# A change to a kernel

A Trainium2 kernel in raw Bass. Each change is traced through the code before it is run; then its result is given, and at the end why.

## The inputs

The reference program's inputs, by name, type and shape:

~~~text
x: float32 [16, 512, 128]
adj: int32 [16, 512, 512]
L0_gnn_Wqkv: float32 [384, 128]
L0_gnn_bqkv: float32 [384]
L0_gnn_Wo: float32 [128, 128]
L0_gnn_bo: float32 [128]
L0_gnn_ln1_g: float32 [128]
L0_gnn_ln1_b: float32 [128]
L0_gnn_W1: float32 [512, 128]
L0_gnn_b1: float32 [512]
L0_gnn_W2: float32 [128, 512]
L0_gnn_b2: float32 [128]
L0_gnn_ln2_g: float32 [128]
L0_gnn_ln2_b: float32 [128]
L1_gnn_adj: float32 [1]
L1_gnn_weight: float32 [4, 128, 128]
L1_gnn_bias: float32 [128]
L2_gnn_W: float32 [128, 128]
L2_gnn_a: float32 [256, 1]
L3_gnn_W: float32 [128, 128]
L3_gnn_b: float32 [128]
L3_gnn_a: float32 [4, 64]
~~~

## The kernel

This version passes the check below. Parts that the changes do not touch are left out, as marked.

~~~python
import numpy as np
import concourse.bass as bass
from concourse import mybir
from contextlib import ExitStack
B, N, D = 16, 512, 128
P = 128
C = N // P
H0, DH = 8, 16
G0 = 2
DFF = 512
F = DFF // P
R = 4
H3, DC = 4, 32
EPS = 1e-5
ALPHA = 0.2
NEG_INF = -9000000000000000.0
NEG_L0 = -1.0e30
BIG = 3.0e38
START = 1
SCALE = float(DH) ** -0.5
WORK = (["q", "k", "v", "ctx0", "ctx1", "ctxT", "wo", "x1T"] + [f"up{f}" for f in range(F)]
        + ["down", "y0T"] + [f"yw{c}" for c in range(C)] + ["rel", "relT", "y1T", "wh", "s2", "pv2", "y2T", "h3",
                                                           "s3", "pv3"])
TILES0 = [(0, h, c) for h in range(H0) for c in range(C)]
TILES2 = [(2, 0, c) for c in range(C)]
TILES3 = [(3, h, c) for h in range(H3) for c in range(C)]
TILES = TILES0 + TILES2 + TILES3
SCORES = TILES0 + [(2, 0)] + [(3, h) for h in range(H3)]
LN = 6
def build(nc, x, xT, adj, adjT, wqT, wkT, wvT, bq, bk, bv, woT, bo, w1T, b1, w2T, b2, ln1g, ln1b, ln2g, ln2b,
          rel_w, rel_b, w2g, w2gT, a2g, w3T, w3, b3c, b3r, a3, out):
    f32, bf16, i32 = mybir.dt.float32, mybir.dt.bfloat16, mybir.dt.int32
    ALU, ACT = mybir.AluOpType, mybir.ActivationFunctionType
    with ExitStack() as ctx:
        def sb(name, shape, dt=f32):
            return ctx.enter_context(nc.sbuf_tensor(name, shape, dt))
        def sem(name):
            return ctx.enter_context(nc.semaphore(name))
        def bank(name, shape=(P, 512)):
            return ctx.enter_context(nc.psum_tensor(name, list(shape), f32))
        wq_s, wk_s = sb("wq_s", [P, P]), sb("wk_s", [P, P])
        bq_s, bk_s = sb("bq_s", [P, 1]), sb("bk_s", [P, 1])
        wv_s, bv_s = sb("wv_s", [P, P]), sb("bv_s", [P, P])
# ... lines 44 to 52 left out
        LOADS = [(wq_s, wqT), (wk_s, wkT), (bq_s, bq), (bk_s, bk), (wv_s, wvT), (bv_s, bv), (wo_s, woT), (bo_s, bo),
                 (w1_s, w1T), (b1_s, b1), (w2_s, w2T), (b2_s, b2), (ln1g_s, ln1g), (ln1b_s, ln1b), (ln2g_s, ln2g),
                 (ln2b_s, ln2b), (relw_s, rel_w), (relb_s, rel_b), (w2g_s, w2g), (w2gT_s, w2gT), (a2_s, a2g),
                 (w3T_s, w3T), (w3_s, w3), (b3c_s, b3c), (b3r_s, b3r), (a3_s, a3)]
        ident = sb("ident", [P, P])
        offdiag = sb("offdiag", [P, C, 512], bf16)
        half_neg = sb("half_neg", [P, C])
        b3w = sb("b3w", [P, P])
        wa_s = sb("wa_s", [P, 2 + 2 * H3])
        wd_s = sb("wd_s", [P, 1 + H3, P])
        c3 = sb("c3", [P, 2 * H3])
        c3s = sb("c3s", [P, H3])
        xT_s, x_s = sb("xT_s", [P, 512]), sb("x_s", [P, C, P])
        adj_s, adjT_s = sb("adj_s", [P, C, 512], i32), sb("adjT_s", [P, C, 512], i32)
        bias0, bias2, bias3 = (sb(f"bias{k}", [P, C, 512], bf16) for k in (0, 2, 3))
        relT = sb("relT", [P, R, C, 512], bf16)
        qT, kT = sb("qT", [P, 512]), sb("kT", [P, 512])
        bqs = sb("bqs", [P, 1])
        head_rows = sb("head_rows", [P, H0])
        V = sb("V", [P, C * H0, 32])
        masked = sb("masked", [P, 2, 512])
        probs = sb("probs", [P, 2, 512])
        probsT_flat = sb("probsT", [P, 2 * 4 * C * 512])
        probsT = probsT_flat.rearrange("p (u h c i) -> p u h c i", u=2, h=4, c=C)
        leaky = sb("leaky", [P, 2, 512])
        aux = sb("aux", [P, 4, 512])
        targets_line = sb("targets_line", [P, 2, 512])
        qh = aux
        targets, line = aux[:, 0:2, :], aux[:, 2:4, :]
        negmax, den, rden = (sb(n, [P, len(TILES)]) for n in ("negmax", "den", "rden"))
        ctx_s = sb("ctx_s", [P, G0, 512])
        rden0 = sb("rden0", [P, G0, C, 4])
        ctxn, ctxnT = sb("ctxn", [P, C, H0, DH]), sb("ctxnT", [P, 512])
        waited = sb("waited", [P, 8])
        t_s, u_s = sb("t_s", [P, C, P]), sb("u_s", [P, C, P])
        stats, mv = sb("stats", [P, C, 6]), sb("mv", [P, C, 2])
        vare, rstd = sb("vare", [P, C]), sb("rstd", [P, C])
        x1, x1T, hT = sb("x1", [P, C, P]), sb("x1T", [P, 512]), sb("hT", [P, F, 512])
        y0T = y1T = y2T = x1T
        x2 = sb("x2", [P, C, P])
        y0 = sb("y0", [P, C, P])
        yrest = leaky
        ysplit = probsT_flat[:, C * 512:C * 512 + C * 3 * R * P // 2].bitcast(bf16)\
            .rearrange("p (c s n) -> p c s n", c=C, s=3)
        adjmax = ysplit[:, :, 0, :]
        relo = pv3_s = ctxnT
        y1 = sb("y1", [P, C, P])
        wh = sb("wh", [P, C, P])
        s_c = sb("s_c", [P, C, 1 + H3])
        y2 = sb("y2", [P, C, P])
        h3 = wh
        y3 = sb("y3", [P, C, P])
        scores = [bank(f"scores_ps{k}") for k in range(2)]
        tr = [bank(f"tr_ps{k}") for k in range(2)]
        acc = bank("acc_ps")
        work = [bank(f"work_ps{k}") for k in range(3)]
        weights_loaded = sem("weights_loaded")
        pool_const, dve_const, prep_ps, prep_sb = (sem(n) for n in ("pool_const", "dve_const", "prep_ps", "prep_sb"))
        xT_loaded, x_loaded, adj_loaded = sem("xT_loaded"), sem("x_loaded"), sem("adj_loaded")
        masks_ready, x_used = sem("masks_ready"), sem("x_used")
        qh_ready = sem("qh_ready")
        work_done = sem("work_done")
        work_out = [sem(f"work_out{k}") for k in range(3)]
        scores_done = sem("scores_done")
        d_copied = sem("d_copied")
        line_done = sem("line_done")
        masked_done = sem("masked_done")
# ... lines 120 to 128 left out
        STARTED = [masks_ready, x_used, *work_out, masked_done, exp_done, turned, probsT_act, probsT_dve, acc_out,
                   ylo, d_copied, y3_free]
        NT, NW = len(TILES), len(WORK)
        def uses(b, name):
            n = WORK.index(name)
            return work_out[n % 3], START + b * len(range(n % 3, NW, 3)) + n // 3
        def out_of(b, name):
            s, n = uses(b, name)
            return s, n + 1
        def before(b, total, n, slots=2):
            return START + b * total + max(n - slots + 1, 0)
        block = ctx.enter_context(nc.Block())
        def flat(t):
            return t.rearrange("p c d -> p (c d)")
        def chunks(t):
            return t.rearrange("p (c d) -> p c d", c=C)
        def each_chunk(row):
            return row[:].unsqueeze(1).broadcast_to([P, C, P])
        @block.sync
        def _(sp):
            for dst, src in LOADS:
                sp.dma_start(dst[:], src).then_inc(weights_loaded, 16)
            with sp.Fori(0, B) as b:
                sp.wait_ge(masks_ready, START + b)
                sp.dma_start(adj_s[:], adj[b].rearrange("(c p) j -> p c j", p=P)).then_inc(adj_loaded, 16)
                sp.dma_start(adjT_s[:], adjT[b].rearrange("(c p) j -> p c j", p=P)).then_inc(adj_loaded, 16)
                sp.wait_ge(x_used, START + b)
                sp.dma_start(xT_s[:], xT[b]).then_inc(xT_loaded, 16)
                sp.dma_start(x_s[:], x[b].rearrange("(c p) d -> p c d", p=P)).then_inc(x_loaded, 16)
            sp.wait_ge(masks_ready, START + B)
            sp.dma_start(adj_s[:], adj[0].rearrange("(c p) j -> p c j", p=P)).then_inc(adj_loaded, 16)
            sp.dma_start(adjT_s[:], adjT[0].rearrange("(c p) j -> p c j", p=P)).then_inc(adj_loaded, 16)
            sp.wait_ge(stored, B * 16)
        @block.gpsimd
        def _(pool):
            for s in STARTED:
                nc.gpsimd.sem_inc(s, START)
            nc.gpsimd.memset(ident[:], 0.0).then_inc(pool_const, 1)
            nc.gpsimd.memset(offdiag[:], NEG_L0).then_inc(pool_const, 1)
            nc.gpsimd.memset(half_neg[:], -0.5).then_inc(pool_const, 1)
            pool.wait_ge(pool_const, 3)
            nc.gpsimd.affine_select(out=ident[:], in_=ident[:], compare_op=ALU.not_equal, fill=1.0, base=0,
                                    pattern=[[-1, P]], channel_multiplier=1).then_inc(pool_const, 1)
            nc.gpsimd.affine_select(out=offdiag[:], in_=offdiag[:], compare_op=ALU.not_equal, fill=0.0, base=0,
                                    pattern=[[P, C], [-1, 512]], channel_multiplier=1).then_inc(pool_const, 1)
            nc.gpsimd.memset(head_rows[:], 1.0).then_inc(pool_const, 1)
            pool.wait_ge(pool_const, 6)
            nc.gpsimd.affine_select(out=head_rows[:], in_=head_rows[:], compare_op=ALU.is_ge, fill=0.0, base=0,
                                    pattern=[[-DH, H0]], channel_multiplier=1).then_inc(pool_const, 1)
            pool.wait_ge(pool_const, 7)
            nc.gpsimd.affine_select(out=head_rows[:], in_=head_rows[:], compare_op=ALU.is_ge, fill=0.0, base=DH - 1,
                                    pattern=[[DH, H0]], channel_multiplier=-1).then_inc(pool_const, 1)
            pool.wait_ge(pool_const, 8)
            def heads(b):
                pool.wait_ge(*out_of(b, "q"))
                for h in range(H0):
                    if h >= 4:
                        pool.wait_ge(scores_done, b * len(SCORES) + C * (h - 3))
                    nc.gpsimd.tensor_tensor(qh[:, h % 4, :], qT[:], head_rows[:, h:h + 1].broadcast_to([P, 512]),
                                            ALU.mult).then_inc(qh_ready, 1)
            def power(b, n):
                pool.wait_ge(ln_var, b * LN + n + 1)
                nc.gpsimd.tensor_tensor(rstd[:], vare[:], half_neg[:], ALU.pow).then_inc(ln_rstd, 1)
            def lines(b, tiles, first, bias):
                pool.wait_ge(masks_ready, START + b + 1)
                for t, (layer, h, c) in enumerate(tiles):
                    n = SCORES.index((layer, h)) - len(TILES0)
                    pool.wait_ge(d_copied, START + b * (1 + H3) + n + 1)
                    pool.wait_ge(masked_done, START + b * NT + first + max(t - 1, 0))
                    nc.gpsimd.tensor_tensor(line[:, t % 2, :], targets_line[:, n % 2, :], bias[:, c, :], ALU.add)\
                        .then_inc(line_done, 1)
            def layers(b):
                for n in range(4):
                    power(b, n)
                lines(b, TILES2, len(TILES0), bias2)
                power(b, 4)
                lines(b, TILES3, len(TILES0) + C, bias3)
                power(b, 5)
            def store(b):
                pool.wait_ge(ln_out, b * LN + LN)
                pool.dma_start(out[b].rearrange("(c p) d -> p c d", p=P), y3[:]).then_inc(stored, 16)
            heads(0)
            with pool.Fori(0, B - 1) as b:
                layers(b)
                store(b)
                heads(b + 1)
                pool.wait_ge(stored, b * 16 + 16)
                nc.gpsimd.sem_inc(y3_free, 1)
            layers(B - 1)
            store(B - 1)
        @block.tensor
        def _(pe):
            pe.wait_ge(weights_loaded, 16 * len(LOADS))
            pe.wait_ge(dve_const, 3)
            pe.wait_ge(pool_const, 5)
            nc.tensor.matmul(work[0][:, 0:2], w2gT_s[:], a2_s[:], start=True, stop=True)
            nc.tensor.matmul(work[0][:, 2:2 + 2 * H3], w3_s[:], a3_s[:], start=True, stop=True)
            nc.tensor.matmul(work[0][:, 16:16 + 2 * H3], b3w[:], a3_s[:], start=True, stop=True).then_inc(prep_ps, 1)
            pe.wait_ge(prep_sb, 1)
            with pe.Fori(0, B) as b:
                def begin(name):
                    pe.wait_ge(*uses(b, name))
                    return work[WORK.index(name) % 3]
                def transposes(name, src):
                    w = begin(name)
                    for c in range(C):
                        ins = nc.tensor.transpose(w[:, c * P:(c + 1) * P], src(c), ident[:])
                    ins.then_inc(work_done, 1)
                def project(name, xt, w_s):
                    w = begin(name)
                    for c in range(C):
                        ins = nc.tensor.matmul(w[:, c * P:(c + 1) * P], xt[:, c * P:(c + 1) * P], w_s,
                                               start=True, stop=True)
                    ins.then_inc(work_done, 1)
                def turn(t):
                    pe.wait_ge(exp_done, START + b * NT + t + 1)
                    pe.wait_ge((probsT_act, probsT_dve)[t % 2], START + b * (NT // 2) + t // 2)
                    for c in range(C):
                        ins = nc.tensor.transpose(tr[t % 2][:, c * P:(c + 1) * P],
                                                  probs[:, t % 2, c * P:(c + 1) * P], ident[:])
                    ins.then_inc(turned, 1)
                def probsT_full(tiles):
                    pe.wait_ge(probsT_act, START + b * (NT // 2) + tiles // 2)
                    pe.wait_ge(probsT_dve, START + b * (NT // 2) + tiles // 2)
                def pv(n, buf, tiles, value):
                    probsT_full(tiles)
                    pe.wait_ge(acc_out, START + b * 3 + n)
                    for c in range(C):
                        for h in range(4):
                            ins = nc.tensor.matmul(acc[32 * h:32 * h + 32, :], value(c, h), probsT[:, buf, h, c, :],
                                                   start=(c == 0), stop=(c == C - 1), tile_position=(0, 32 * h))
                    ins.then_inc(acc_done, 1)
                pe.wait_ge(xT_loaded, b * 16 + 16)
                for name, w_s in (("q", wq_s), ("k", wk_s)):
                    w = begin(name)
                    nc.tensor.matmul(w[:], w_s[:], xT_s[:], start=True, stop=True).then_inc(work_done, 1)
                project("v", xT_s, wv_s[:])
                for name in ("k", "v"):
                    pe.wait_ge(*out_of(b, name))
                n0 = len(TILES0)
                for t in range(n0 + 2):
                    if t < n0:
                        _l, h, c = TILES0[t]
                        if c == 0:
                            pe.wait_ge(qh_ready, b * H0 + h + 1)
                        pe.wait_ge(masked_done, before(b, NT, t))
                        nc.tensor.matmul(scores[t % 2][:], qh[:, h % 4, c * P:(c + 1) * P], kT[:],
                                         start=True, stop=True).then_inc(scores_done, 1)
                    if t >= 2:
                        turn(t - 2)
                    if t == n0 // 2 + 3:
                        pv(0, 0, n0 // 2, lambda c, h: V[:, c * H0 + h, :])
                pv(1, 1, n0, lambda c, h: V[:, c * H0 + 4 + h, :])
                for g in range(G0):
                    pe.wait_ge(acc_out, START + b * 3 + g + 1)
                    transposes(f"ctx{g}", lambda c: ctx_s[:, g, c * P:(c + 1) * P])
                pe.wait_ge(*out_of(b, "ctx0"))
                pe.wait_ge(*out_of(b, "ctx1"))
                transposes("ctxT", lambda c: ctxn[:, c, :, :].rearrange("p h d -> p (h d)"))
                pe.wait_ge(*out_of(b, "ctxT"))
                project("wo", ctxnT, wo_s[:])
                pe.wait_ge(ln_out, b * LN + 1)
                transposes("x1T", lambda c: x1[:, c, :])
                pe.wait_ge(*out_of(b, "x1T"))
                for f in range(F):
                    w = begin(f"up{f}")
                    nc.tensor.matmul(w[:], w1_s[:, f * P:(f + 1) * P], x1T[:], start=True, stop=True)\
                        .then_inc(work_done, 1)
                for f in range(F):
                    pe.wait_ge(*out_of(b, f"up{f}"))
                w = begin("down")
                for c in range(C):
                    for f in range(F):
                        ins = nc.tensor.matmul(w[:, c * P:(c + 1) * P], hT[:, f, c * P:(c + 1) * P], w2_s[:, f, :],
                                               start=(f == 0), stop=(f == F - 1))
                ins.then_inc(work_done, 1)
                pe.wait_ge(ln_out, b * LN + 3)
                transposes("y0T", lambda c: y0[:, c, :])
# ... lines 307 to 328 left out
                def attend(first, tiles, xt, s_name, wh_name, w_s, s_cols):
                    project(wh_name, xt, w_s)
                    w = begin(s_name)
                    k = s_cols.stop - s_cols.start
                    for c in range(C):
                        ins = nc.tensor.matmul(w[:, c * k:c * k + k], xt[:, c * P:(c + 1) * P], wa_s[:, s_cols],
                                               start=True, stop=True)
                    ins.then_inc(work_done, 1)
                    def targets_of(head):
                        n = SCORES.index(tiles[C * head][:2])
                        pe.wait_ge(masked_done, START + b * NT + n0)
                        pe.wait_ge(d_copied, START + b * (1 + H3) + max(n - n0 - 1, 0))
                        nc.tensor.matmul(scores[n % 2][:], wd_s[:, n - n0, :], xt[:], start=True,
                                         stop=True).then_inc(scores_done, 1)
                    targets_of(0)
                    for t in range(len(tiles) + 1):
                        if t % C == 0 and t + C < len(tiles):
                            targets_of(t // C + 1)
                        if t >= 1:
                            turn(first + t - 1)
# ... lines 349 to 355 left out
                for c in range(C):
                    for cj in range(C):
                        ins = nc.tensor.matmul(w[:, c * P:(c + 1) * P], probsT[:, 0, 0, cj, c * P:(c + 1) * P],
                                               wh[:, cj, :], start=(cj == 0), stop=(cj == C - 1))
                ins.then_inc(work_done, 1)
                pe.wait_ge(ln_out, b * LN + 5)
                transposes("y2T", lambda c: y2[:, c, :])
                pe.wait_ge(*out_of(b, "y2T"))
                attend(n0 + C, TILES3, y2T, "s3", "h3", w3T_s[:], slice(2, 2 + H3))
                pe.wait_ge(*out_of(b, "h3"))
                pv(2, 1, NT, lambda c, h: h3[:, c, h * DC:(h + 1) * DC])
                pe.wait_ge(acc_out, START + b * 3 + 3)
                transposes("pv3", lambda c: pv3_s[:, c * P:(c + 1) * P])
        @block.scalar
        def _(act):
            act.wait_ge(weights_loaded, 16 * len(LOADS))
            act.wait_ge(prep_sb, 1)
            with act.Fori(0, B) as b:
                def take(name):
                    n = WORK.index(name)
                    act.wait_ge(work_done, b * NW + n + 1)
                    return work[n % 3], work_out[n % 3]
                def copy(name, dst):
                    w, read = take(name)
                    nc.scalar.activation(dst, w[:], ACT.Copy).then_inc(read, 1)
                def exps(t):
                    act.wait_ge(masked_done, START + b * NT + t + 1)
                    act.wait_ge(turned, before(b, NT, t))
                    nc.scalar.activation(probs[:, t % 2, :], masked[:, t % 2, :], ACT.Exp, bias=negmax[:, t:t + 1],
                                         scale=-1.0, accum_out=den[:, t:t + 1]).then_inc(exp_done, 1)
                def evacuate(t, buf):
                    act.wait_ge(turned, START + b * NT + t + 1)
                    _l, h, c = TILES[t]
                    nc.scalar.activation(probsT[:, buf, h % 4, :, c * P:(c + 1) * P],
                                         tr[t % 2].rearrange("p (c i) -> p c i", c=C), ACT.Copy)\
                        .then_inc(probsT_act, 1)
                def sums(n, dst):
                    act.wait_ge(acc_done, b * 3 + n + 1)
                    nc.scalar.activation(dst, acc[:], ACT.Copy).then_inc(acc_out, 1)
                w, read = take("q")
                nc.scalar.activation(qT[:], w[:], ACT.Identity, bias=bqs[:], scale=SCALE).then_inc(read, 1)
                w, read = take("k")
                nc.scalar.activation(kT[:], w[:], ACT.Identity, bias=bk_s[:]).then_inc(read, 1)
                n0 = len(TILES0)
                for t in range(n0 + 2):
                    if t < n0:
                        exps(t)
                    if t >= 2 and t % 2 == 0:
                        evacuate(t - 2, (t - 2) // 16)
                    if t == n0 // 2 + 5:
                        sums(0, ctx_s[:, 0, :])
                sums(1, ctx_s[:, 1, :])
                copy("ctxT", ctxnT[:])
                copy("x1T", x1T[:])
                for f in range(F):
                    w, read = take(f"up{f}")
                    nc.scalar.activation(hT[:, f, :], w[:], ACT.Relu, bias=b1_s[:, f:f + 1]).then_inc(read, 1)
                copy("y0T", y0T[:])
                for c in range(C + 1):
                    if c < C:
                        act.wait_ge(work_done, b * NW + WORK.index(f"yw{c}") + 1)
                        nc.scalar.activation(ysplit[:, c, 0, :], work[WORK.index(f"yw{c}") % 3][:], ACT.Copy)\
                            .then_inc(yhi, 1)
                    if c >= 1:
                        act.wait_ge(*out_of(b, f"yw{c - 1}"))
                        nc.scalar.activation(ysplit[:, c - 1, 1, :], yrest[:, (c - 1) % 2, :], ACT.Copy)\
                            .then_inc(ymid, 1)
                w, read = take("rel")
                nc.scalar.activation(relo[:], w[:], ACT.Identity, bias=relb_s[:]).then_inc(read, 1)
                def attend(first, tiles, k0, buf):
                    def copy_targets(head):
                        n = SCORES.index(tiles[C * head][:2]) - n0
                        act.wait_ge(scores_done, b * len(SCORES) + n0 + n + 1)
                        act.wait_ge(masked_done, START + b * NT + n0 + C * max(n - 1, 0))
                        nc.scalar.activation(targets[:, n % 2, :], scores[n % 2][:], ACT.Copy)
                        nc.scalar.activation(targets_line[:, n % 2, :], scores[n % 2][:], ACT.Copy,
                                             scale=ALPHA / (1 - ALPHA))\
                            .then_inc(d_copied, 1)
                    copy_targets(0)
                    for t in range(len(tiles) + 1):
                        if t % C == 1 and t + C - 1 < len(tiles):
                            copy_targets(t // C + 1)
                        if t < len(tiles):
                            exps(first + t)
                        if t >= 1 and (t - 1) % 2 == 0:
                            evacuate(first + t - 1, buf)
                copy("y1T", y1T[:])
                copy("wh", wh[:])
                attend(n0, TILES2, 0, 0)
                copy("y2T", y2T[:])
                attend(n0 + C, TILES3, 1, 1)
                sums(2, pv3_s[:])
        @block.vector
        def _(dve):
            nc.vector.memset(V[:], 1.0).then_inc(dve_const, 1)
            dve.wait_ge(weights_loaded, 16 * len(LOADS))
            nc.vector.tensor_scalar(bqs[:], bq_s[:], SCALE, None, ALU.mult).then_inc(dve_const, 1)
            nc.vector.tensor_copy(b3w[:], b3c_s[:].broadcast_to([P, P])).then_inc(dve_const, 1)
            dve.wait_ge(prep_ps, 1)
            nc.vector.tensor_copy(wa_s[:], work[0][:, 0:2 + 2 * H3]).then_inc(dve_const, 1)
            nc.vector.tensor_copy(c3[:], work[0][:, 16:16 + 2 * H3]).then_inc(dve_const, 1)
            dve.wait_ge(dve_const, 5)
            nc.vector.tensor_copy(wd_s[:, 0, :], wa_s[:, 1:2].broadcast_to([P, P])).then_inc(dve_const, 1)
            for h in range(H3):
                k = 2 + H3 + h
                nc.vector.tensor_copy(wd_s[:, 1 + h, :], wa_s[:, k:k + 1].broadcast_to([P, P])).then_inc(dve_const, 1)
            nc.vector.tensor_tensor(c3s[:], c3[:, 0:H3], c3[:, H3:2 * H3], ALU.add).then_inc(prep_sb, 1)
            dve.wait_ge(prep_sb, 1)
            dve.wait_ge(pool_const, 5)
            dve.wait_ge(adj_loaded, 32)
            nc.vector.tensor_tensor(adjmax, adj_s[:], adjT_s[:], ALU.max).then_inc(dve_chain, 1)
            dve.wait_ge(dve_chain, 1)
            nc.vector.scalar_tensor_tensor(bias0[:], adjmax, 0.0, offdiag[:], ALU.is_le, ALU.mult)\
                .then_inc(dve_chain, 1)
            dve.wait_ge(dve_chain, 2)
            with dve.Fori(0, B) as b:
                nc.vector.sem_clear(dve_chain)
                chain = [0]
                def link(ins):
                    chain[0] += 1
                    ins.then_inc(dve_chain, 1)
                def linked():
                    dve.wait_ge(dve_chain, chain[0])
                def take(name):
                    n = WORK.index(name)
                    dve.wait_ge(work_done, b * NW + n + 1)
                    return work[n % 3], work_out[n % 3]
                def layernorm(n, src, dst, gain=None, shift=None):
                    linked()
                    for c in range(C):
                        link(nc.vector.bn_stats(stats[:, c, :], src[:, c, :]))
                    linked()
                    for c in range(C):
                        link(nc.vector.bn_aggr(mv[:, c, :], stats[:, c, :]))
                    linked()
                    nc.vector.tensor_scalar(vare[:], mv[:, :, 1], EPS, None, ALU.add).then_inc(ln_var, 1)
                    dve.wait_ge(ln_rstd, b * LN + n + 1)
                    if gain is None:
                        for c in range(C):
                            ins = nc.vector.tensor_scalar(dst[:, c, :], src[:, c, :], mv[:, c, 0:1], rstd[:, c:c + 1],
                                                          ALU.subtract, ALU.mult)
                            if c < C - 1:
                                link(ins)
                        ins.then_inc(ln_out, 1)
                    else:
                        for c in range(C):
                            link(nc.vector.tensor_scalar(dst[:, c, :], src[:, c, :], mv[:, c, 0:1], rstd[:, c:c + 1],
                                                         ALU.subtract, ALU.mult))
                        linked()
                        link(nc.vector.tensor_tensor(dst[:], dst[:], each_chunk(gain), ALU.mult))
                        linked()
                        nc.vector.tensor_tensor(dst[:], dst[:], each_chunk(shift), ALU.add).then_inc(ln_out, 1)
                w, read = take("v")
                nc.vector.tensor_tensor(V.rearrange("p (c h) k -> p c h k", c=C)[:, :, :, 0:DH],
                                        w.rearrange("p (c h d) -> p c h d", c=C, h=H0),
                                        bv_s.rearrange("p (h d) -> p h d", h=H0).unsqueeze(1)
                                        .broadcast_to([P, C, H0, DH]), ALU.add).then_inc(read, 1)
                linked()
                def mask(t, src, bias, scale=1.0):
                    nc.vector.tensor_tensor_reduce(out=masked[:, t % 2, :], in0=src, in1=bias, scale=-scale, scalar=BIG,
                                                   op0=ALU.add, op1=ALU.min, accum_out=negmax[:, t:t + 1])\
                        .then_inc(masked_done, 1)
                def evacuate(t, buf):
                    dve.wait_ge(turned, START + b * NT + t + 1)
                    _l, h, c = TILES[t]
                    nc.vector.tensor_copy(probsT[:, buf, h % 4, :, c * P:(c + 1) * P],
                                          tr[t % 2].rearrange("p (c i) -> p c i", c=C)).then_inc(probsT_dve, 1)
                def other_mask(k):
                    if k == 0:
                        link(nc.vector.tensor_scalar(bias2[:], adj_s[:], 0.0, NEG_INF, ALU.is_le, ALU.mult))
                    elif k == 1:
                        link(nc.vector.tensor_scalar(bias3[:], adj_s[:], 1.0, NEG_INF, ALU.not_equal, ALU.mult))
                    else:
                        ins = nc.vector.tensor_scalar(relT[:, k - 2, :, :], adjT_s[:], float(k - 1), None,
                                                      ALU.is_equal)
                        if k < 1 + R:
                            link(ins)
                        else:
                            ins.then_inc(masks_ready, 1)
# ... lines 535 to 556 left out
                w, read = take("wo")
                nc.vector.tensor_tensor(flat(u_s), w[:], flat(t_s), ALU.add).then_inc(read, 1)
                dve.wait_ge(*out_of(b, "wo"))
                layernorm(0, u_s, x1, ln1g_s, ln1b_s)
                dve.wait_ge(ln_out, b * LN + 1)
                link(nc.vector.tensor_tensor(t_s[:], x1[:], each_chunk(b2_s), ALU.add))
                linked()
                w, read = take("down")
                nc.vector.tensor_tensor(flat(u_s), w[:], flat(t_s), ALU.add).then_inc(read, 1)
                dve.wait_ge(*out_of(b, "down"))
                layernorm(1, u_s, x2, ln2g_s, ln2b_s)
                dve.wait_ge(ln_out, b * LN + 2)
                nc.vector.tensor_tensor(flat(t_s), flat(x_s), flat(x2), ALU.add).then_inc(x_used, 1)
                dve.wait_ge(x_used, START + b + 1)
                layernorm(2, t_s, y0)
                for c in range(C + 1):
# ... lines 573 to 588 left out
                def attend(first, tiles, k0, buf):
                    for t in range(len(tiles) + 2):
                        if t < len(tiles):
                            _l, h, c = tiles[t]
                            n = SCORES.index(tiles[t][:2]) - n0
                            dve.wait_ge(d_copied, START + b * (1 + H3) + n + 1)
                            dve.wait_ge(exp_done, START + b * NT + first + max(t - 1, 0))
                            dve.wait_ge(line_done, b * len(TILES2 + TILES3) + first - n0 + t + 1)
                            link(nc.vector.tensor_scalar(leaky[:, t % 2, :], targets[:, n % 2, :],
                                                         s_c[:, c, k0 + h:k0 + h + 1], 0.0, ALU.add, ALU.max))
                            linked()
                            mask(first + t, leaky[:, t % 2, :], line[:, t % 2, :], 1 - ALPHA)
                        if t >= 2 and (t - 2) % 2 == 1:
                            evacuate(first + t - 2, buf)
# ... lines 603 to 645 left out
def kernel(**inputs):
# ... lines 647 to 650 left out
    def rows(a):
        return np.broadcast_to(a, (P, a.size))
    a3 = v["L3_gnn_a"]
# ... lines 654 to 670 left out
    }
    nc = bacc.Bacc("TRN2", target_bir_lowering=False, num_devices=1)
    data, args = {}, []
    for name, a in arrays.items():
        data[f"{name}_in"] = np.ascontiguousarray(a)
        args.append(nc.dram_tensor(f"{name}_in", a.shape, mybir.dt.from_np(a.dtype), kind="ExternalInput").ap())
    args.append(nc.dram_tensor("out", v["x"].shape, mybir.dt.float32, kind="ExternalOutput").ap())
    build(nc, *args)
    return run_bass_kernel_spmd(nc, [data], core_ids=[0]).results[0]["out"]
~~~

## The check

Each version is built for the chip and then run in the instruction-level simulator with its race detector on. The run must end, and the outputs must be finite and agree with the reference within bounds. A version can fail by a data race, a semaphore race, a deadlock, NaN or inf, wrong values, a read of memory that it has not written, or a refusal by the build. The simulator fills memory that was never written with NaN and refuses most reads of bytes that still belong to an earlier tile.

## Change 1, to the kernel above

~~~diff
--- before.py
+++ after.py
@@ -18,7 +18,7 @@
 BIG = 3.0e38
 START = 1
 SCALE = float(DH) ** -0.5
-WORK = (["q", "k", "v", "ctx0", "ctx1", "ctxT", "wo", "x1T"] + [f"up{f}" for f in range(F)]
+WORK = (["ctx0", "ctx1", "ctxT", "wo", "q", "k", "v", "x1T"] + [f"up{f}" for f in range(F)]
         + ["down", "y0T"] + [f"yw{c}" for c in range(C)] + ["rel", "relT", "y1T", "wh", "s2", "pv2", "y2T", "h3",
                                                            "s3", "pv3"])
 TILES0 = [(0, h, c) for h in range(H0) for c in range(C)]
@@ -27,8 +27,10 @@
 TILES = TILES0 + TILES2 + TILES3
 SCORES = TILES0 + [(2, 0)] + [(3, h) for h in range(H3)]
 LN = 6
+PRODUCTS = [(0, 0), (0, 1), (1, 0), (1, 1), (0, 2), (2, 0), (1, 2), (2, 1)]
+assert len(PRODUCTS) * DH == P
 def build(nc, x, xT, adj, adjT, wqT, wkT, wvT, bq, bk, bv, woT, bo, w1T, b1, w2T, b2, ln1g, ln1b, ln2g, ln2b,
-          rel_w, rel_b, w2g, w2gT, a2g, w3T, w3, b3c, b3r, a3, out):
+          rel_w, rel_b, w2g, w2gT, a2g, w3T, w3, b3c, b3r, a3, parts_d, out):
     f32, bf16, i32 = mybir.dt.float32, mybir.dt.bfloat16, mybir.dt.int32
     ALU, ACT = mybir.AluOpType, mybir.ActivationFunctionType
     with ExitStack() as ctx:
@@ -66,9 +68,8 @@
         adj_s, adjT_s = sb("adj_s", [P, C, 512], i32), sb("adjT_s", [P, C, 512], i32)
         bias0, bias2, bias3 = (sb(f"bias{k}", [P, C, 512], bf16) for k in (0, 2, 3))
         relT = sb("relT", [P, R, C, 512], bf16)
-        qT, kT = sb("qT", [P, 512]), sb("kT", [P, 512])
+        stack = sb("stack", [P, 2, H0, 512], bf16)
         bqs = sb("bqs", [P, 1])
-        head_rows = sb("head_rows", [P, H0])
         V = sb("V", [P, C * H0, 32])
         masked = sb("masked", [P, 2, 512])
         probs = sb("probs", [P, 2, 512])
@@ -77,10 +78,12 @@
         leaky = sb("leaky", [P, 2, 512])
         aux = sb("aux", [P, 4, 512])
         targets_line = sb("targets_line", [P, 2, 512])
-        qh = aux
+        qk = targets_line
         targets, line = aux[:, 0:2, :], aux[:, 2:4, :]
+        parts = aux.rearrange("p a i -> p (a i)")[:, 0:3 * 512].bitcast(bf16).rearrange("p (s q i) -> p s q i", s=3, q=2)
+        qk_rest = leaky
         negmax, den, rden = (sb(n, [P, len(TILES)]) for n in ("negmax", "den", "rden"))
-        ctx_s = sb("ctx_s", [P, G0, 512])
+        ctx_s = leaky
         rden0 = sb("rden0", [P, G0, C, 4])
         ctxn, ctxnT = sb("ctxn", [P, C, H0, DH]), sb("ctxnT", [P, 512])
         waited = sb("waited", [P, 8])
@@ -89,17 +92,17 @@
         vare, rstd = sb("vare", [P, C]), sb("rstd", [P, C])
         x1, x1T, hT = sb("x1", [P, C, P]), sb("x1T", [P, 512]), sb("hT", [P, F, 512])
         y0T = y1T = y2T = x1T
-        x2 = sb("x2", [P, C, P])
+        x2 = u_s
         y0 = sb("y0", [P, C, P])
         yrest = leaky
         ysplit = probsT_flat[:, C * 512:C * 512 + C * 3 * R * P // 2].bitcast(bf16)\
             .rearrange("p (c s n) -> p c s n", c=C, s=3)
         adjmax = ysplit[:, :, 0, :]
         relo = pv3_s = ctxnT
-        y1 = sb("y1", [P, C, P])
+        y1 = x1
         wh = sb("wh", [P, C, P])
         s_c = sb("s_c", [P, C, 1 + H3])
-        y2 = sb("y2", [P, C, P])
+        y2 = y0
         h3 = wh
         y3 = sb("y3", [P, C, P])
         scores = [bank(f"scores_ps{k}") for k in range(2)]
@@ -110,7 +113,9 @@
         pool_const, dve_const, prep_ps, prep_sb = (sem(n) for n in ("pool_const", "dve_const", "prep_ps", "prep_sb"))
         xT_loaded, x_loaded, adj_loaded = sem("xT_loaded"), sem("x_loaded"), sem("adj_loaded")
         masks_ready, x_used = sem("masks_ready"), sem("x_used")
-        qh_ready = sem("qh_ready")
+        first_ps, first_sb = sem("first_ps"), sem("first_sb")
+        split_step = sem("split_step")
+        parts_stored, stack_loaded = sem("parts_stored"), sem("stack_loaded")
         work_done = sem("work_done")
         work_out = [sem(f"work_out{k}") for k in range(3)]
         scores_done = sem("scores_done")
@@ -148,16 +153,35 @@
         def _(sp):
             for dst, src in LOADS:
                 sp.dma_start(dst[:], src).then_inc(weights_loaded, 16)
-            with sp.Fori(0, B) as b:
-                sp.wait_ge(masks_ready, START + b)
+            def load_adj(b):
                 sp.dma_start(adj_s[:], adj[b].rearrange("(c p) j -> p c j", p=P)).then_inc(adj_loaded, 16)
                 sp.dma_start(adjT_s[:], adjT[b].rearrange("(c p) j -> p c j", p=P)).then_inc(adj_loaded, 16)
-                sp.wait_ge(x_used, START + b)
-                sp.dma_start(xT_s[:], xT[b]).then_inc(xT_loaded, 16)
+            def load_x(b):
                 sp.dma_start(x_s[:], x[b].rearrange("(c p) d -> p c d", p=P)).then_inc(x_loaded, 16)
-            sp.wait_ge(masks_ready, START + B)
-            sp.dma_start(adj_s[:], adj[0].rearrange("(c p) j -> p c j", p=P)).then_inc(adj_loaded, 16)
-            sp.dma_start(adjT_s[:], adjT[0].rearrange("(c p) j -> p c j", p=P)).then_inc(adj_loaded, 16)
+            def stack_parts(b):
+                sp.wait_ge(split_step, b * 4 + 4)
+                sp.dma_start(parts_d, parts[:]).then_inc(parts_stored, 16)
+                sp.wait_ge(parts_stored, b * 16 + 16)
+                for k, pair in enumerate(PRODUCTS):
+                    for side, part in enumerate(pair):
+                        sp.dma_start(stack[k * DH:(k + 1) * DH, side, :, :],
+                                     parts_d[:, part, side, :].rearrange("(h d) i -> d h i", d=DH))\
+                            .then_inc(stack_loaded, 16)
+            def ahead(b, following):
+                sp.wait_ge(masks_ready, START + b + 1)
+                load_adj(following)
+                sp.dma_start(xT_s[:], xT[following]).then_inc(xT_loaded, 16)
+                stack_parts(b + 1)
+            sp.dma_start(xT_s[:], xT[0]).then_inc(xT_loaded, 16)
+            load_adj(0)
+            load_x(0)
+            stack_parts(0)
+            with sp.Fori(0, B - 1) as b:
+                ahead(b, b + 1)
+                sp.wait_ge(x_used, START + b + 1)
+                load_x(b + 1)
+            ahead(B - 1, 0)
+            sp.wait_ge(stack_loaded, (B + 1) * 16 * 2 * len(PRODUCTS))
             sp.wait_ge(stored, B * 16)
         @block.gpsimd
         def _(pool):
@@ -171,21 +195,15 @@
                                     pattern=[[-1, P]], channel_multiplier=1).then_inc(pool_const, 1)
             nc.gpsimd.affine_select(out=offdiag[:], in_=offdiag[:], compare_op=ALU.not_equal, fill=0.0, base=0,
                                     pattern=[[P, C], [-1, 512]], channel_multiplier=1).then_inc(pool_const, 1)
-            nc.gpsimd.memset(head_rows[:], 1.0).then_inc(pool_const, 1)
-            pool.wait_ge(pool_const, 6)
-            nc.gpsimd.affine_select(out=head_rows[:], in_=head_rows[:], compare_op=ALU.is_ge, fill=0.0, base=0,
-                                    pattern=[[-DH, H0]], channel_multiplier=1).then_inc(pool_const, 1)
-            pool.wait_ge(pool_const, 7)
-            nc.gpsimd.affine_select(out=head_rows[:], in_=head_rows[:], compare_op=ALU.is_ge, fill=0.0, base=DH - 1,
-                                    pattern=[[DH, H0]], channel_multiplier=-1).then_inc(pool_const, 1)
-            pool.wait_ge(pool_const, 8)
-            def heads(b):
-                pool.wait_ge(*out_of(b, "q"))
-                for h in range(H0):
-                    if h >= 4:
-                        pool.wait_ge(scores_done, b * len(SCORES) + C * (h - 3))
-                    nc.gpsimd.tensor_tensor(qh[:, h % 4, :], qT[:], head_rows[:, h:h + 1].broadcast_to([P, 512]),
-                                            ALU.mult).then_inc(qh_ready, 1)
+            pool.wait_ge(pool_const, 5)
+            def split(b):
+                nc.gpsimd.tensor_copy(parts[:, 0], qk[:]).then_inc(split_step, 1)
+                pool.wait_ge(split_step, b * 4 + 1)
+                nc.gpsimd.tensor_tensor(qk_rest[:], qk[:], parts[:, 0], ALU.subtract).then_inc(split_step, 1)
+                pool.wait_ge(split_step, b * 4 + 2)
+                nc.gpsimd.tensor_copy(parts[:, 1], qk_rest[:]).then_inc(split_step, 1)
+                pool.wait_ge(split_step, b * 4 + 3)
+                nc.gpsimd.tensor_tensor(parts[:, 2], qk_rest[:], parts[:, 1], ALU.subtract).then_inc(split_step, 1)
             def power(b, n):
                 pool.wait_ge(ln_var, b * LN + n + 1)
                 nc.gpsimd.tensor_tensor(rstd[:], vare[:], half_neg[:], ALU.pow).then_inc(ln_rstd, 1)
@@ -198,7 +216,11 @@
                     nc.gpsimd.tensor_tensor(line[:, t % 2, :], targets_line[:, n % 2, :], bias[:, c, :], ALU.add)\
                         .then_inc(line_done, 1)
             def layers(b):
-                for n in range(4):
+                power(b, 0)
+                for name in ("q", "k"):
+                    pool.wait_ge(*out_of(b, name))
+                split(b + 1)
+                for n in range(1, 4):
                     power(b, n)
                 lines(b, TILES2, len(TILES0), bias2)
                 power(b, 4)
@@ -207,11 +229,11 @@
             def store(b):
                 pool.wait_ge(ln_out, b * LN + LN)
                 pool.dma_start(out[b].rearrange("(c p) d -> p c d", p=P), y3[:]).then_inc(stored, 16)
-            heads(0)
+            pool.wait_ge(first_sb, 2)
+            split(0)
             with pool.Fori(0, B - 1) as b:
                 layers(b)
                 store(b)
-                heads(b + 1)
                 pool.wait_ge(stored, b * 16 + 16)
                 nc.gpsimd.sem_inc(y3_free, 1)
             layers(B - 1)
@@ -225,6 +247,14 @@
             nc.tensor.matmul(work[0][:, 2:2 + 2 * H3], w3_s[:], a3_s[:], start=True, stop=True)
             nc.tensor.matmul(work[0][:, 16:16 + 2 * H3], b3w[:], a3_s[:], start=True, stop=True).then_inc(prep_ps, 1)
             pe.wait_ge(prep_sb, 1)
+            pe.wait_ge(xT_loaded, 16)
+            for w, w_s in zip(scores, (wq_s, wk_s)):
+                nc.tensor.matmul(w[:], w_s[:], xT_s[:], start=True, stop=True).then_inc(first_ps, 1)
+            for c in range(C):
+                ins = nc.tensor.matmul(tr[0][:, c * P:(c + 1) * P], xT_s[:, c * P:(c + 1) * P], wv_s[:],
+                                       start=True, stop=True)
+            ins.then_inc(first_ps, 1)
+            pe.wait_ge(first_sb, 3)
             with pe.Fori(0, B) as b:
                 def begin(name):
                     pe.wait_ge(*uses(b, name))
@@ -258,21 +288,13 @@
                             ins = nc.tensor.matmul(acc[32 * h:32 * h + 32, :], value(c, h), probsT[:, buf, h, c, :],
                                                    start=(c == 0), stop=(c == C - 1), tile_position=(0, 32 * h))
                     ins.then_inc(acc_done, 1)
-                pe.wait_ge(xT_loaded, b * 16 + 16)
-                for name, w_s in (("q", wq_s), ("k", wk_s)):
-                    w = begin(name)
-                    nc.tensor.matmul(w[:], w_s[:], xT_s[:], start=True, stop=True).then_inc(work_done, 1)
-                project("v", xT_s, wv_s[:])
-                for name in ("k", "v"):
-                    pe.wait_ge(*out_of(b, name))
+                pe.wait_ge(stack_loaded, b * 32 * len(PRODUCTS) + 32 * len(PRODUCTS))
                 n0 = len(TILES0)
                 for t in range(n0 + 2):
                     if t < n0:
                         _l, h, c = TILES0[t]
-                        if c == 0:
-                            pe.wait_ge(qh_ready, b * H0 + h + 1)
                         pe.wait_ge(masked_done, before(b, NT, t))
-                        nc.tensor.matmul(scores[t % 2][:], qh[:, h % 4, c * P:(c + 1) * P], kT[:],
+                        nc.tensor.matmul(scores[t % 2][:], stack[:, 0, h, c * P:(c + 1) * P], stack[:, 1, h, :],
                                          start=True, stop=True).then_inc(scores_done, 1)
                     if t >= 2:
                         turn(t - 2)
@@ -287,6 +309,11 @@
                 transposes("ctxT", lambda c: ctxn[:, c, :, :].rearrange("p h d -> p (h d)"))
                 pe.wait_ge(*out_of(b, "ctxT"))
                 project("wo", ctxnT, wo_s[:])
+                pe.wait_ge(xT_loaded, b * 16 + 32)
+                for name, w_s in (("q", wq_s), ("k", wk_s)):
+                    w = begin(name)
+                    nc.tensor.matmul(w[:], w_s[:], xT_s[:], start=True, stop=True).then_inc(work_done, 1)
+                project("v", xT_s, wv_s[:])
                 pe.wait_ge(ln_out, b * LN + 1)
                 transposes("x1T", lambda c: x1[:, c, :])
                 pe.wait_ge(*out_of(b, "x1T"))
@@ -370,6 +397,13 @@
         def _(act):
             act.wait_ge(weights_loaded, 16 * len(LOADS))
             act.wait_ge(prep_sb, 1)
+            def q_out(bank, read):
+                nc.scalar.activation(qk[:, 0, :], bank[:], ACT.Identity, bias=bqs[:], scale=SCALE).then_inc(read, 1)
+            def k_out(bank, read):
+                nc.scalar.activation(qk[:, 1, :], bank[:], ACT.Identity, bias=bk_s[:]).then_inc(read, 1)
+            act.wait_ge(first_ps, 2)
+            q_out(scores[0], first_sb)
+            k_out(scores[1], first_sb)
             with act.Fori(0, B) as b:
                 def take(name):
                     n = WORK.index(name)
@@ -392,10 +426,6 @@
                 def sums(n, dst):
                     act.wait_ge(acc_done, b * 3 + n + 1)
                     nc.scalar.activation(dst, acc[:], ACT.Copy).then_inc(acc_out, 1)
-                w, read = take("q")
-                nc.scalar.activation(qT[:], w[:], ACT.Identity, bias=bqs[:], scale=SCALE).then_inc(read, 1)
-                w, read = take("k")
-                nc.scalar.activation(kT[:], w[:], ACT.Identity, bias=bk_s[:]).then_inc(read, 1)
                 n0 = len(TILES0)
                 for t in range(n0 + 2):
                     if t < n0:
@@ -406,6 +436,8 @@
                         sums(0, ctx_s[:, 0, :])
                 sums(1, ctx_s[:, 1, :])
                 copy("ctxT", ctxnT[:])
+                q_out(*take("q"))
+                k_out(*take("k"))
                 copy("x1T", x1T[:])
                 for f in range(F):
                     w, read = take(f"up{f}")
@@ -441,6 +473,7 @@
                             evacuate(first + t - 1, buf)
                 copy("y1T", y1T[:])
                 copy("wh", wh[:])
+                act.wait_ge(parts_stored, b * 16 + 32)
                 attend(n0, TILES2, 0, 0)
                 copy("y2T", y2T[:])
                 attend(n0 + C, TILES3, 1, 1)
@@ -462,6 +495,13 @@
             nc.vector.tensor_tensor(c3s[:], c3[:, 0:H3], c3[:, H3:2 * H3], ALU.add).then_inc(prep_sb, 1)
             dve.wait_ge(prep_sb, 1)
             dve.wait_ge(pool_const, 5)
+            def v_out(bank, read):
+                nc.vector.tensor_tensor(V.rearrange("p (c h) k -> p c h k", c=C)[:, :, :, 0:DH],
+                                        bank.rearrange("p (c h d) -> p c h d", c=C, h=H0),
+                                        bv_s.rearrange("p (h d) -> p h d", h=H0).unsqueeze(1)
+                                        .broadcast_to([P, C, H0, DH]), ALU.add).then_inc(read, 1)
+            dve.wait_ge(first_ps, 3)
+            v_out(tr[0], first_sb)
             dve.wait_ge(adj_loaded, 32)
             nc.vector.tensor_tensor(adjmax, adj_s[:], adjT_s[:], ALU.max).then_inc(dve_chain, 1)
             dve.wait_ge(dve_chain, 1)
@@ -505,12 +545,6 @@
                         link(nc.vector.tensor_tensor(dst[:], dst[:], each_chunk(gain), ALU.mult))
                         linked()
                         nc.vector.tensor_tensor(dst[:], dst[:], each_chunk(shift), ALU.add).then_inc(ln_out, 1)
-                w, read = take("v")
-                nc.vector.tensor_tensor(V.rearrange("p (c h) k -> p c h k", c=C)[:, :, :, 0:DH],
-                                        w.rearrange("p (c h d) -> p c h d", c=C, h=H0),
-                                        bv_s.rearrange("p (h d) -> p h d", h=H0).unsqueeze(1)
-                                        .broadcast_to([P, C, H0, DH]), ALU.add).then_inc(read, 1)
-                linked()
                 def mask(t, src, bias, scale=1.0):
                     nc.vector.tensor_tensor_reduce(out=masked[:, t % 2, :], in0=src, in1=bias, scale=-scale, scalar=BIG,
                                                    op0=ALU.add, op1=ALU.min, accum_out=negmax[:, t:t + 1])\
@@ -560,6 +594,7 @@
                 layernorm(0, u_s, x1, ln1g_s, ln1b_s)
                 dve.wait_ge(ln_out, b * LN + 1)
                 link(nc.vector.tensor_tensor(t_s[:], x1[:], each_chunk(b2_s), ALU.add))
+                v_out(*take("v"))
                 linked()
                 w, read = take("down")
                 nc.vector.tensor_tensor(flat(u_s), w[:], flat(t_s), ALU.add).then_inc(read, 1)
@@ -674,6 +709,7 @@
     for name, a in arrays.items():
         data[f"{name}_in"] = np.ascontiguousarray(a)
         args.append(nc.dram_tensor(f"{name}_in", a.shape, mybir.dt.from_np(a.dtype), kind="ExternalInput").ap())
+    args.append(nc.dram_tensor("parts", (P, 3, 2, N), mybir.dt.bfloat16, kind="Internal").ap())
     args.append(nc.dram_tensor("out", v["x"].shape, mybir.dt.float32, kind="ExternalOutput").ap())
     build(nc, *args)
     return run_bass_kernel_spmd(nc, [data], core_ids=[0]).results[0]["out"]
~~~

### Trace

1. Hunks in order.
- WORK: `q,k,v` move from places 0-2 to 4-6; ctx0, ctx1, ctxT and wo become 0-3.
- PRODUCTS, and the argument `parts_d`.
- SBUF: qT, kT, head_rows go; `stack` [128,2,8,512] bf16 comes; qk = targets_line; parts is a view on aux; qk_rest = ctx_s = leaky; x2 = u_s, y1 = x1, y2 = y0.
- Semaphores: qh_ready goes; first_ps, first_sb, split_step, parts_stored, stack_loaded come.
- SP: loads run one batch ahead, with a DRAM round trip through parts_d into stack.
- Pool: heads gives way to split.
- PE: a prologue projects q, k, v into scores[0], scores[1], tr[0]; in the loop these projections follow wo, and the score matmuls read stack.
- ACT: q_out, k_out in prologue and loop, and a wait on parts_stored.
- DVE: v_out in prologue and loop.
- Host: an Internal DRAM tensor.

2. WORK counts. The length stays 28 and x1T stays 7. Banks: ctx0 0, ctx1 1, ctxT 2, wo 0, q 1, k 2, v 0, x1T 1, up0 2, up1 0. The PE order is ctx0, ctx1, ctxT, wo, q, k, v, x1T, so `work_done` matches `b * NW + n + 1`. For b=0, q waits for work_out[1] >= 2 (ctx1 out), k for work_out[2] >= 2, v for work_out[0] >= 3 (ctx0 and wo out). Each bank's next use waits for the previous drain, so increments of one work_out from several engines stay ordered.

3. Shapes. Parts takes 1536 fp32 columns, that is 3072 bf16 = 3*2*512. Each stack load has destination [16,8,512] and source `"(h d) i -> d h i"` [16,8,512], with partitions in dim 0 only. A score matmul has bf16 on both sides, K=128, N=512, one bank. Pool touches SBUF only in split. All are legal. Stack adds 16384 bytes per partition; qT, kT, ctx_s, x2, y1, y2 give back 2048+2048+4096+3*2048 = 14336, head_rows 32. The net growth is about 2 KiB; lines 44-52 are left out, so no total can be formed.

4. DMA counts. Each stack_parts issues 16 loads: 256. PE waits for 256 at b=0, 512 at b=1, 4096 at b=15; the end waits for 17*256 = 4352, which stack_parts(0..16) supplies. Only full totals are waited for, so completion order among the loads does not matter. xT_loaded: 16 in the prologue, then PE wants b*16+32, supplied by `ahead(b, ...)`. The count agrees on the last trip through `ahead(B - 1, 0)`.

5. Can SP stall the rest? ahead(0) waits for masks_ready 2, which comes from the attention of batch 0, fed by stack_parts(0). It then loads adj[1] and xT[1] before it blocks on split_step 8. The q matmul of iteration 0 needs only xT and bank 1, so split(1) can run. load_x(1) follows x_used 2, which iteration 0 reaches with x[0]. No cycle appears.

6. Reuse of stack and parts_d. Does stack_parts(b+1) overwrite bytes in use? Its first wait is split_step (b+1)*4+4; Pool reaches that after out_of q and k; q is behind all score matmuls of b and behind PE's stack_loaded wait for b. The Trainium skill's TensorE page says matmuls complete in program order. Both reuses are ordered. The DRAM write to read goes through `sp.wait_ge(parts_stored, b * 16 + 16)`.

7. xT_s: the overwrite in ahead(b) follows masks_ready from DVE, which has passed take("v") of b-1 or `dve.wait_ge(first_ps, 3)`. Ordered.

8. Aux and targets_line in the loop. ACT writes qk after the exps of batch b-1, whose masked_done implies the lines were read. copy_targets in batch b overwrites qk and parts after `act.wait_ge(parts_stored, b * 16 + 32)`, the store of split(b+1). Pool's line writes wait for d_copied after that. Ordered.

9. Leaky. ctx_s is read by the PE transposes before q, so split(b+1) writes qk_rest later. DVE's yrest comes after ln_rstd of power(b,1), behind split on Pool. Each Q7 core does its share of split before its share of power, so that completion covers split's reads. Lines 573-588 are left out, but layernorm(2) stands before them.

10. V and the other aliases. v_out in iteration b follows the ctx work, hence both pv reads; PE's next pv is behind up1, whose bank 0 use waits for v's drain. u_s as x2 is an in-place, same-index LayerNorm after the statistics were waited for. x1/y1 and y0/y2 are rewritten after their transposes, as far as the printed lines show; lines 603-645 are left out.

11. Prologue semaphores. first_ps has one incrementing engine: q, k, v in order give 1, 2, 3, so waits 2 and 3 are exact. first_sb has three increments from two engines: `q_out(scores[0], first_sb)` and `k_out(scores[1], first_sb)` on ACT, and `v_out(tr[0], first_sb)` on DVE. PE waits for 3, the full total. Pool does `pool.wait_ge(first_sb, 2)` and then split(0). Which two increments does this 2 mean? The intent is q and k.

12. Is v_out ordered after k_out? DVE's waits before v_out are prep_sb 1, pool_const 5 and first_ps 3; none comes from k_out. The v matmuls are not held by first_sb either: `pe.wait_ge(first_sb, 3)` follows them. ACT starts q_out at first_ps 2 and then runs k_out, each over 512 columns; by the skill's figures that is above half a microsecond apiece. DVE needs only the four small v matmuls and one 512-column pass. So the sequence q (1), v (2), then Pool released while k_out runs is permitted and plausible.

13. Consequence. Split(0)'s first instruction is `tensor_copy(parts[:, 0], qk[:])`, which reads qk[:,1,:], k_out's destination. Pool has no other wait covering k_out. The wait for 2 can be met by {q,k} or {q,v}: different increments meet it, on an unordered pair. The possible read of k_out's bytes before they are written, or a memory race on them, follows from that same wait.

14. Any comparable wait elsewhere? split_step has Pool alone; parts_stored has one DMA per round; stack_loaded is waited for at totals only. masks_ready and x_used add Pool's START to DVE's increments, and START+b+1 needs both. None has the fault.

15. Weighing. The layout and the batch-ahead counts hold on the printed lines. The one fault is Pool's first_sb wait, present before the loop whatever the schedule; the unordered read of qk is its effect. A semaphore race is forecast as the first failure, with the data race on qk next in line.

Verdict before the run: it fails with a semaphore race (chance of passing: 5 in 100).

### Result

The version failed with a semaphore race.

~~~text
SemaphoreRace: DVE (I-1916) increments semaphore 111:first_sb from 2 to 3 and is not ordered after Pool (I-204)'s wait for it >= 2, which can be met by Activation (I-1433) (incremented it to 1), Activation (I-1434) (incremented it to 2) and also by Activation (I-1433) (incremented it to 1) and this update: on hardware the wait may pass after either.
~~~

## Trying a fix

Steps 11 to 13 found it: Pool (I-204) waits for `first_sb` 2, Activation (I-1433, I-1434) is `q_out` and `k_out`, and DVE (I-1916) is `v_out`, unordered with `k_out`. Only the full total, 3, proves both ACT writes; one wait is edited.

~~~diff
--- before.py
+++ after.py
@@ -230,5 +230,5 @@
                 pool.wait_ge(ln_out, b * LN + LN)
                 pool.dma_start(out[b].rearrange("(c p) d -> p c d", p=P), y3[:]).then_inc(stored, 16)
-            pool.wait_ge(first_sb, 2)
+            pool.wait_ge(first_sb, 3)
             split(0)
             with pool.Fori(0, B - 1) as b:
~~~

All three increments are now needed, and none follows, so no subset can release `split(0)` before `k_out`. No cycle forms: `v_out` needs `first_ps` 3, `prep_sb` and `pool_const` 5, all supplied without `split(0)`. Space and other counts stay. The remaining risk is a fault that the prologue message hid, in the left-out uses of the aliases `x1`/`y1` and `y0`/`y2` or in the looser sums of products; the printed waits look sound. Chance of passing: 86 in 100.

The patched version passed the check.

The pass confirms that waiting for 3 at this one place is enough and that no fault hidden by the message shows; the patched version was not run on a chip. The patch cures the fault. It gives up one overlap: `split(0)` now also waits for `v_out`, whose V it does not read. The forecast's risk in the uses of `x1`/`y1` and `y0`/`y2` was a guess at left-out lines.

## Why change 1 failed

The deciding rule is in the message: a wait for a count must not be one that different increments can meet when the last of them is ordered neither after the wait nor after the increments it counted. Before the change the outputs of q, k and v were counted on three semaphores, the `work_out` of their banks, so an increment for v could not stand in for one for k. A chip would be exposed too: the Trainium skill's architecture page says engines run in parallel and synchronize only through semaphores.

The trace in hindsight. The forecast was right, for the right cause; steps 11 to 13 decided it. Step 12's list of DVE's waits before `v_out` is incomplete, and so is the list in the try: DVE also waits for `weights_loaded`, `prep_ps` 1 and `dve_const` 5 there. None of these comes from `k_out` or from `split(0)`, so both conclusions stand. Step 3's words "Pool touches SBUF only in split" hold only if they mean that `split` touches nothing but SBUF, since `power` and `lines` use SBUF too. Recounted: 28 WORK names, 256 per round of stack loads, 4352 at the end, and 280 + 0.833 × 512, about 706 ns, per ACT pass, since the bias of `q_out` and of `k_out` is a per-partition pointer operand. Steps 3, 9 and 10 rested partly on left-out lines (44 to 52, 573 to 588, 603 to 645). The unwritten read or data race on `qk`, named second, is not in the message; the patched version passed without it, since waiting for 3 covers `k_out`.

To carry over. When increments that are not ordered among themselves share a semaphore, whether from engines or DMAs, check each wait that does not need all of them. An increment that the wait does not count, but that could stand in for one that it counts, must be ordered after the wait or after the increments that it counts. Otherwise it can stand in for an intended one, and the wait does not protect the buffer read after it.
